# A change to a kernel

A Trainium2 kernel in Tile. Each change is traced through the code before it is run; then its result is given, and at the end why.

## The inputs

The reference program's inputs, by name, type and shape:

~~~text
x: float32 [6250, 256]
src: int32 [100000]
dst: int32 [100000]
L0_gnn_W: float32 [256, 256]
L0_mix_w_qkv: float32 [768, 256, 5]
L0_mix_bn_gamma: float32 [768]
L0_mix_bn_beta: float32 [768]
L0_mix_w_dw: float32 [768, 1, 5]
L0_mix_w_pw: float32 [768, 32, 1]
L0_mix_w_res: float32 [256, 512, 1]
L0_mix_b_res: float32 [256]
L0_ffn_W_gat: float32 [256, 16]
L0_ffn_att_src: float32 [4, 4]
L0_ffn_att_dst: float32 [4, 4]
L0_ffn_b_gat: float32 [16]
L0_ffn_ln_gamma: float32 [16]
L0_ffn_ln_beta: float32 [16]
L0_ffn_W1: float32 [4, 256, 512]
L0_ffn_b1: float32 [4, 512]
L0_ffn_W2: float32 [4, 512, 256]
L0_ffn_b2: float32 [4, 256]
L0_ffn_edge_index: int32 [2, 131072]
L1_gnn_W: float32 [2, 256, 256]
L1_gnn_b: float32 [2, 256]
L1_gnn_resW: float32 [256, 256]
L1_gnn_resb: float32 [256]
L1_mix_w_qkv: float32 [1536, 256]
L1_mix_w_out: float32 [256, 512]
L1_mix_b_out: float32 [256]
L1_ffn_gamma: float32 [256]
L1_ffn_beta: float32 [256]
L1_ffn_Wr: float32 [256, 8]
L1_ffn_br: float32 [8]
L1_ffn_W1: float32 [8, 256, 512]
L1_ffn_b1: float32 [8, 512]
L1_ffn_W2: float32 [8, 512, 256]
L1_ffn_b2: float32 [8, 256]
~~~

## The kernel

This version passes the check below. Parts that the changes do not touch are left out, as marked.

~~~python
import math
from contextlib import ExitStack, nullcontext
from types import SimpleNamespace
import concourse.bass as bass
import concourse.tile as tile
from concourse import mybir
from concourse._compat import with_exitstack
F32 = mybir.dt.float32
F32R = mybir.dt.float32r
BF16 = mybir.dt.bfloat16
I32 = mybir.dt.int32
U16 = mybir.dt.uint16
AF = mybir.ActivationFunctionType
ALU = mybir.AluOpType
AX = mybir.AxisListType
# ... lines 16 to 18 left out
PSUM = bass.MemoryType.PSUM
DRAM = bass.MemoryType.DRAM
P = 128
N = 6250
D = 256
NG = 49
NPAD = NG * P
LAST = N - (NG - 1) * P
NB = NG + 1
# ... lines 28 to 30 left out
ATANH_MAX = 0.5 * math.log((1.0 + MAXN32) / (1.0 - MAXN32))
# ... lines 32 to 38 stand in the diff
def chunks(total, size):
    return [(i, min(size, total - i)) for i in range(0, total, size)]
class Env:
    def __init__(self, ctx, tc):
        self.ctx, self.tc, self.nc = ctx, tc, tc.nc
        self.cp = ctx.enter_context(tc.tile_pool(name="consts", bufs=1))
        self.big = ctx.enter_context(tc.tile_pool(name="big", bufs=1))
        self.sp = ctx.enter_context(tc.tile_pool(name="small", bufs=2))
        self.dp = ctx.enter_context(tc.tile_pool(name="dram", bufs=1, space=DRAM))
        nc, cp = self.nc, self.cp
        self.iota = cp.tile([P, P], F32, name="iota")
        nc.gpsimd.iota(self.iota, pattern=[[1, P]], base=0, channel_multiplier=0,
                       allow_small_or_imprecise_dtypes=True)
        part = cp.tile([P, 1], F32, name="part")
        nc.gpsimd.iota(part, pattern=[[0, 1]], base=0, channel_multiplier=1,
                       allow_small_or_imprecise_dtypes=True)
        self.part = part
        self.ident = cp.tile([P, P], F32, name="ident")
        nc.vector.tensor_scalar(self.ident, self.iota, part, None, op0=ALU.is_equal)
        self.step = cp.tile([P, P], F32, name="step")
        nc.vector.tensor_scalar(self.step, self.iota, -1.0, part, op0=ALU.add, op1=ALU.is_equal)
        nc.vector.tensor_tensor(self.step, self.ident, self.step, op=ALU.subtract)
        nc.vector.tensor_scalar(self.step[:, :1], part, P - 1.0, None, op0=ALU.is_equal)
        nc.vector.tensor_scalar(self.step[:1, :1], self.step[:1, :1], 1.0, None, op0=ALU.add)
        nc.vector.tensor_scalar(self.step, self.step, 0.5, None, op0=ALU.mult)
# ... lines 64 to 66 left out
        nc.vector.tensor_scalar(self.valid, part, float(LAST), None, op0=ALU.is_lt)
# ... lines 68 to 79 left out
        shape = list(like.shape)
# ... lines 81 to 97 left out
        self.tc.keep_in_program_order(self.nc.scalar.preload_act_table_set("natural_log_exp_and_others"))
    def clip_factor(self, out, ss):
        self.rsqrt(out, ss, floor=1e-18, log=True)
        self.nc.vector.tensor_scalar(out, out, ATANH_MAX, 1.0, op0=ALU.mult, op1=ALU.min)
    def stats(self, mv, x):
        st = self.sp.tile([P, 6], F32, tag="bn6", bufs=4, name="bn6")
        self.nc.vector.bn_stats(st, x)
        self.nc.vector.bn_aggr(mv, st)
    def transpose2(self, out, x, pp, tag="tp", dve=False):
        nc = self.nc
        ps = pp.tile([P, 4, P], F32, tag=tag, bufs=2, name="tp")[:, :2]
# ... lines 109 to 133 left out
class Bitonic:
    def __init__(self, e, X, pp, F, streams):
        self.e, self.nc, self.X, self.pp, self.F, self.streams = e, e.nc, X, pp, F, streams
        self.cur = {s: 0 for s in streams}
        self.levels = (F * P - 1).bit_length()
        self.hold = {}
# ... lines 140 to 145 left out
        self.cur[s] = 1 - c
# ... lines 147 to 160 left out
        c, F = k - 7, self.F
# ... lines 162 to 170 left out
        for b0, n in chunks(s[1] - s[0], 4):
            ps = self.pp.tile([P, 512], F32, tag="srt", bufs=2, name="srt_ps")
# ... lines 173 to 180 left out
        self.hold[s] = r
# ... lines 182 to 185 left out
        for ps, b0, n in self.hold[s]:
# ... lines 187 to 193 left out
        D, nb = d // P, self.F // P
        at = {b0 + i: ps[:, i * P : (i + 1) * P] for s in self.streams for ps, b0, n in self.hold[s] for i in range(n)}
# ... lines 196 to 203 left out
    def wide(self, d):
        for s in self.streams:
            a, o = self.swap(s)
        F = self.F
        at = F // (2 * d) * 2 * d
# ... lines 209 to 212 left out
        if at < F:
            m = max(0, F - at - d)
            if m:
# ... lines 216 to 222 stand in the diff
            w += [lambda k=k, c=c, s=s: self.stage(s, 1 << c, k) for k in range(1, 7) for c in range(k - 1, -1, -1)]
            w += stages(s, 6) + [lambda s=s: self.turn(s, 8)]
        for k in range(8, self.levels + 1):
            top = k - 8
# ... lines 227 to 244 stand in the diff
        self.T = self.C + NG * run
        assert self.C % max(run, 1) == 0
        self.F = -(-self.T // P) * P
        nb = self.F // P
        self.streams = [(0, (nb + 1) // 2), ((nb + 1) // 2, nb)]
    def space(self, wp):
        self.X = [wp.tile([P, self.F], F32, name=f"{self.name}_X{i}") for i in range(2)]
    def load_edges(self, t, ap, fill, most):
        nc, C = self.e.nc, self.C
# ... lines 254 to 261 left out
    def prepare(self, wp, key_ap, other_ap, n_act=0):
        e, C, nc = self.e, self.C, self.e.nc
        X = self.X
# ... lines 265 to 280 left out
        nc, C = self.e.nc, self.C
        n_act = n_act // 8 * 8 if n_act < C else C
# ... lines 283 to 286 left out
    def count(self, wp, pp, deg, n_act=0):
        e, C, nc = self.e, self.C, self.e.nc
        n_act = n_act // 8 * 8 if n_act < C else C
        ps = [pp.tile([P, NG], F32, tag="srt", bufs=2, name=f"deg_ps{i}") if m else None
              for i, m in enumerate((n_act, C - n_act))]
# ... lines 292 to 297 left out
            og = wp.tile([P, NG, 8], BF16, tag="og", bufs=2, name="og")
# ... lines 299 to 304 left out
                        ol = wp.tile([P, 4, P], BF16, tag="ola", bufs=2, name="ol")
# ... lines 306 to 308 left out
                ol = wp.tile([P, P, 8], BF16, tag="s_t", bufs=2, name="ol")
# ... lines 310 to 320 left out
                d = pp.tile([P, NG], F32, tag="srt", bufs=2, name="runs_ps")
# ... lines 322 to 329 left out
        at = len(more) / (len(w) + 1)
        mixed, j = [], 0
# ... lines 332 to 343 left out
    def pads(self, wp, pp, deg):
        e, C, T, F, nc = self.e, self.C, self.T, self.F, self.e.nc
        X = self.X[0].bitcast(I32)
        ps = pp.tile([P, NG], F32, tag="srt", bufs=2, name="cnt_ps")
        nc.tensor.matmul(ps, e.ones, deg, start=True, stop=True)
        need_i = wp.tile([P, NG], I32, tag="need_i", name="need_i")
        nc.vector.tensor_scalar(need_i, ps, -1.0, None, op0=ALU.mult)
        nc.vector.tensor_scalar(need_i, need_i, self.run * P - 1, None, op0=ALU.bitwise_and)
        need = wp.tile([P, 2, NG], F32, tag="need", name="need")
        nc.vector.tensor_copy(need[:, 0], need_i)
        for r in range(self.run):
            nc.vector.tensor_scalar(need[:, 1], need[:, 0], -float(r * P), e.part, op0=ALU.add, op1=ALU.is_gt)
            at = wp.tile([P, NG], F32, tag="pad_at", name="pad_at")
            nc.vector.tensor_scalar(at, e.iota[:, :NG], 256.0, -256.0 * NG, op0=ALU.mult, op1=ALU.add)
            nc.vector.tensor_tensor(at, at, need[:, 1], op=ALU.mult)
# ... lines 359 to 366 left out
        nc, C = self.e.nc, self.C
# ... lines 368 to 372 left out
    def mark(self):
        X = self.X[0].bitcast(I32)
# ... lines 375 to 381 stand in the diff
        w += [(lambda i=i: count[i](), 2.0) for i in range(-(-self.C // 8) + 1)]
        if self.run:
            return w + [lambda: self.pads(wp, pp, deg)] + self.sort(pp) + [lambda: self.finish(wp)]
# ... lines 385 to 398 stand in the diff
        self.gidx, self.dl = K, other[:, :T]
        self.gts = wp.tile([1, T], I32, tag=f"{self.name}_lg", name=f"{self.name}_gts")
        nc.vector.tensor_scalar(self.gts, K[:1], 21, 63, op0=ALU.logical_shift_right, op1=ALU.bitwise_and)
        nc.vector.tensor_scalar(dl, K, 13, 255, op0=ALU.logical_shift_right, op1=ALU.bitwise_and)
        nc.vector.tensor_copy(self.dl, dl)
        nc.vector.tensor_scalar(K, K, 8191, None, op0=ALU.bitwise_and)
    def save_rows(self):
        X = self.X[self.net.cur[self.streams[0]]].bitcast(I32)
        self.rows = self.e.dp.tile([1, 1 + self.F * P + 1024], I32, name=f"{self.name}_rows")
        o = self.rows[0, 1 : 1 + self.F * P]
        self.e.nc.sync.dma_start(o.rearrange("(b q j) -> q b j", q=P, j=P), X.rearrange("q (b j) -> q b j", j=P))
    def groups(self, t, engines=(DVE,)):
        n = min(REGS, self.T - t)
        _, regs = self.e.nc.values_load_multi_w_load_instructions(
            self.gts[0:1, t : t + n], engines=list(engines), min_val=0, max_val=NG,
            skip_runtime_bounds_check_because="groups are below 49, or 49 for tiles that are none")
# ... lines 415 to 421 left out
class Tiles:
    run = 1
    def __init__(self, e, wp, kept, kept_g, name, t0, T):
        self.e, self.T = e, T
        t = wp.tile([P, 2, T], F32, name=f"{name}_kept")
        e.nc.sync.dma_start(t, kept[:, :, t0 : t0 + T])
        self.gidx, self.dl = t[:, 0].bitcast(I32), t[:, 1]
        self.gts = wp.tile([1, T], I32, name=f"{name}_gts")
        e.nc.sync.dma_start(self.gts, kept_g[:, t0 : t0 + T])
# ... lines 431 to 437 stand in the diff
    def __init__(self, e, name, n_edges):
        super().__init__(e, name, n_edges)
        self.bins = NG - self.LOW, NG * self.LOW
        self.T = self.C + self.bins[0]
        self.F = -(-(self.C + sum(self.bins)) // P) * P
        self.low0 = self.F - self.C - self.bins[1]
        self.trash = ((self.bins[0] << 21) | (128 << 13) | N)
        cp, dp = e.cp, e.dp
# ... lines 446 to 449 left out
        self.kept_l = dp.tile([P, 2, self.F - self.low0], BF16, name=f"{name}_kept_l")
        self.kept_s = dp.tile([P, self.F - self.low0], F32, name=f"{name}_kept_s")
    def temp(self, wp, shape, dt=I32):
        return wp.tile(shape, dt, tag="s_t", bufs=2, name="s_t")
    def prepare(self, wp, key_ap, other_ap, n_act=0):
        nc, C = self.e.nc, self.C
        key, code = (self.X[i].bitcast(I32)[:, :C] for i in (1, 0))
        t0, t1 = (self.temp(wp, [P, self.F - self.low0])[:, :C] for _ in range(2))
# ... lines 458 to 463 left out
        nc.vector.scalar_tensor_tensor(code, key, 2.0, t0, op0=ALU.mult, op1=ALU.subtract)
# ... lines 465 to 469 left out
        nc.vector.tensor_scalar(t1, oth, 7, None, op0=ALU.arith_shift_right)
# ... lines 471 to 476 left out
        nc.vector.tensor_tensor(t1, t1, code, op=ALU.bitwise_xor)
        nc.vector.tensor_tensor(t1, t1, t0, op=ALU.bitwise_and)
        nc.vector.tensor_tensor(code, code, t1, op=ALU.bitwise_xor)
    def begin_pairs(self, pp):
        self.pairs_ps = pp.tile([self.LOW, NG], F32, tag="srt", bufs=2, name="pairs_ps")
        self.counted = 0
    def end_pairs(self, wp):
        self.pairs = wp.tile([self.LOW, NG], F32, name="pairs")
        self.e.nc.vector.tensor_copy(self.pairs, self.pairs_ps)
    def count_pairs(self, wp, iota8, og, c0, n):
        nc, C = self.e.nc, self.C
        o = wp.tile([P, NG, 8], BF16, tag="og2", bufs=2, name="og2")
# ... lines 489 to 494 left out
    def pads(self, wp, pp, deg):
        e, C, F, nc, L = self.e, self.C, self.F, self.e.nc, self.LOW
        H, B = self.bins[0], sum(self.bins)
        ps = pp.tile([P, 512], F32, tag="srt", bufs=2, name="cnt_ps")
        nc.tensor.matmul(ps[:, :NG], e.ones, deg, start=True, stop=True)
        ps2 = pp.tile([P, 512], F32, tag="srt", bufs=2, name="cnt2_ps")
        for g in range(L):
            sel = wp.tile([L, P], F32, tag="og2", bufs=2, name="pairs_sel")
# ... lines 503 to 505 left out
        ni = wp.tile([P, B], I32, tag="ola", bufs=2, name="bins_i")
# ... lines 507 to 527 left out
        for b0, w in chunks(self.bins[1], P):
# ... lines 529 to 531 left out
        X = self.X[0].bitcast(I32)
# ... lines 533 to 540 left out
        nc, T, low = self.e.nc, self.T, slice(self.low0, self.F)
        K, o = K.bitcast(I32), other.bitcast(I32)
        t0, t1 = (self.temp(wp, [P, self.F - self.low0]) for _ in range(2))
        nc.vector.tensor_scalar(o[:, low], K[:, low], 15, 4095, op0=ALU.logical_shift_right, op1=ALU.bitwise_and)
        same = t1.bitcast(F32)
# ... lines 546 to 554 left out
        K, o, dl = K[:, :T], o[:, :T], other[:, :T]
        nc.vector.tensor_scalar(o, K, 21, 63, op0=ALU.logical_shift_right, op1=ALU.bitwise_and)
        gts = wp.tile([1, T], I32, tag=f"{self.name}_lg", name=f"{self.name}_gts")
# ... lines 558 to 561 left out
        nc.vector.tensor_scalar(K, K, 8191, None, op0=ALU.bitwise_and)
        nc.vector.tensor_scalar(K, K, float(N), None, op0=ALU.min)
# ... lines 564 to 567 left out
        self.main = Tiles(self.e, wp, self.kept, self.kept_g, f"{self.name}_m", 0, self.HIGH_TILES)
    def rest(self, wp):
        return Tiles(self.e, wp, self.kept, self.kept_g, f"{self.name}_r", self.HIGH_TILES, self.T - self.HIGH_TILES)
    def more(self, i):
        return self.e.nc.values_load(self.n_tiles[:, i : i + 1], min_val=0, max_val=self.F,
                                     skip_runtime_bounds_check_because="the sort has as many tiles")
class Pairs:
    def __init__(self, srt):
        self.e, self.srt = srt.e, srt
        self.blocks = srt.e.dp.tile([(srt.F + 1) * P, P], F32, name="pair_blocks")
    def clear(self, wp):
        z = wp.tile([P, P], F32, name="pair_z")
        self.e.nc.vector.memset(z, 0.0)
# ... lines 581 to 607 stand in the diff
                nc.vector.scalar_tensor_tensor(o[:, i], prev[0], same[:, t + i : t + i + 1], s.ps[:, i],
# ... lines 609 to 616 left out
    def sums(self, wp, pp, tag, table, acc):
# ... lines 618 to 634 left out
        def end():
            for k in range(2):
# ... lines 637 to 639 left out
                for i in range(L):
# ... lines 641 to 647 stand in the diff
        self.work = [w if isinstance(w, tuple) else (w, 1.0) for w in work]
        self.per = sum(w for _, w in self.work) / max(steps, 1)
        self.goal = self.done = 0.0
        self.at = 0
    def step(self):
        self.goal += self.per
        while self.at < len(self.work) and self.done + self.work[self.at][1] / 2 <= self.goal + 1e-6:
            f, w = self.work[self.at]
            with self.tc.high_priority(offset=self.ahead) if self.ahead else nullcontext():
                f()
            self.done += w
            self.at += 1
    def finish(self):
        while self.at < len(self.work):
# ... lines 662 to 670 stand in the diff
    for t in range(srt.T):
        with e.tc.high_priority(offset=ahead):
# ... lines 673 to 700 left out
def layernorm_terms(e, name):
    mv = e.cp.tile([P, NG, 2], F32, tag="ln_mv", name=f"{name}_mv")
    rs = e.cp.tile([P, NG], F32, tag="ln_rs", name=f"{name}_rs")
    nb = e.cp.tile([P, NG], F32, tag="ln_nb", name=f"{name}_nb")
    return mv, rs, nb
def layernorm_finish(e, mv, rs, nb):
    e.rsqrt(rs, mv[:, :, 1], bias=EPS)
    e.nc.vector.scalar_tensor_tensor(nb, mv[:, :, 0], -1.0, rs, op0=ALU.mult, op1=ALU.mult)
# ... lines 709 to 920 left out
    def finish(self, c4):
        e, nc = self.e, self.e.nc
        rn = self.wp.tile([P, NG], F32, name="m_rn")
        e.rsqrt(rn, self.ss, floor=1e-30)
        nc.vector.tensor_tensor(c4, self.ss, rn, op=ALU.mult)
        nc.scalar.activation(c4, c4, AF.Tanh)
        nc.vector.tensor_scalar(c4, c4, MAXN, None, op0=ALU.min)
        nc.vector.tensor_tensor(c4, c4, rn, op=ALU.mult)
def layer0_first(e, a, srts, router, pairs):
# ... lines 930 to 936 left out
    table = e.dp.tile([NPAD, D], F32, name="table0")
    mv, rs, nb = layernorm_terms(e, "ln0")
    with e.tc.tile_pool(name="p0", bufs=1) as wp, e.tc.tile_pool(name="p0_ps", bufs=1, space=PSUM) as pp:
        e.signs = Signs(e, wp)
        f = wp.tile([P, NG], F32, name="log_f")
        tscale = wp.tile([P, NG], F32, name="tscale")
        s_src.space(wp)
        s_gat.space(wp)
        mix = Mix0(e, wp, pp, hT, a)
        with e.tc.tile_pool(name="p0a", bufs=1) as w0:
            s_src.prepare(w0, a["src"], a["dst"], s_src.C * 28 // 100)
            router.clear(w0)
            pairs.clear(w0)
            for g0, n in chunks(NG, 4):
                load_nodes(e, acc[:, g0 : g0 + n], a["x"], g0, n)
            nc.vector.memset(acc[:, NG], 0.0)
            w0T = w0.tile([P, 2, D], F32, name="w0")
            nc.sync.dma_start(w0T, a["g0_WT"].rearrange("(k p) o -> p k o", p=P))
            for g in range(NG):
                e.stats(mv[:, g], acc[:, g])
            layernorm_finish(e, mv, rs, nb)
            ss = w0.tile([P, NG], F32, name="xn_ss")
            nc.vector.tensor_tensor(ss, rs, rs, op=ALU.mult)
            nc.vector.scalar_tensor_tensor(ss, mv[:, :, 1], float(D), ss, op0=ALU.mult, op1=ALU.mult)
            logmap_factor(e, w0, f, ss)
            nc.vector.tensor_tensor(rs, rs, f, op=ALU.mult)
            nc.vector.tensor_tensor(nb, nb, f, op=ALU.mult)
            for w in s_src.count(w0, pp, deg_s, s_src.C * 28 // 100):
                w()
            s_src.pads(w0, pp, deg_s)
            nc.vector.tensor_scalar(deg_s, deg_s, 1.0, None, op0=ALU.add)
            e.rsqrt(deg_s, deg_s)
            nc.vector.tensor_scalar(f, f, 0.25, None, op0=ALU.max)
            nc.vector.reciprocal(f, f)
            nc.vector.tensor_tensor(tscale, deg_s, f, op=ALU.mult)
            e.log_table()
            net = Interleave(s_src.sort(pp), 4 * NG)
            for g in range(NG):
                nc.scalar.activation(acc[:, g], acc[:, g], AF.Identity, bias=nb[:, g : g + 1], scale=rs[:, g : g + 1])
                e.transpose2(hT[:, g], acc[:, g], pp, tag="agg")
                net.step()
# ... lines 978 to 987 stand in the diff
            net.finish()
            s_src.finish(wp)
        with e.tc.tile_pool(name="p1", bufs=1, reuse_waits="tile") as w1:
# ... lines 991 to 997 stand in the diff
                x = w1.tile([P, 4, D], F32, tag="m_vv", bufs=2, name="x_in")
                load_nodes(e, x[:, :n], a["x"], g0, n)
                for j in range(n):
                    nc.vector.scalar_tensor_tensor(ft[:, g0 + j], ft[:, g0 + j], c4[:, g0 + j : g0 + j + 1], x[:, j],
                                                   op0=ALU.mult, op1=ALU.add)
    return ft, acc, deg_s
def normalize(e, out, xs, g, rs, nb):
    e.nc.scalar.activation(out, xs[:, g], AF.Identity, bias=nb[:, g : g + 1], scale=rs[:, g : g + 1])
# ... lines 1006 to 1031 left out
class Router:
    CH = 80
    def __init__(self, e, srt):
        self.e, self.srt = e, srt
        self.slots = srt.F * P
        assert srt.n == self.slots
        dram = lambda shape, name: e.dp.tile(shape, F32, name=name)
        self.table = dram([NPAD, 20], "gat_table")
        self.target = dram([NPAD, 4], "gat_target")
        self.at_first = dram([self.slots + NPAD, 4], "gat_first")
        self.sums = dram([self.slots + 1, 24], "gat_sums")
        self.carried = dram([NPAD + 2 * P, 24], "gat_carried")
        self.writes = []
        self.first_i = e.cp.tile([P, NG], I32, name="gat_first_i")
        self.last_i = e.cp.tile([P, NG], I32, name="gat_last_i")
        self.used = e.cp.tile([1, 1], I32, name="gat_used")
    def clear(self, wp):
        nc = self.e.nc
        z = wp.tile([P, 512], F32, name="gat_z")
        nc.vector.memset(z, 0.0)
# ... lines 1052 to 1059 stand in the diff
        v = self.carried[:].rearrange("(p r) c -> p r c", p=P)
        nc.sync.dma_start(v, none[:, None, :].to_broadcast(list(v.shape)))
# ... lines 1062 to 1314 left out
class Experts:
# ... lines 1316 to 1328 left out
    def run(self, xs, yT, gates, g0, n):
# ... lines 1330 to 1340 left out
        for x in range(E + 1):
# ... lines 1342 to 1351 left out
            if prev is not None:
                for j in range(n):
                    ps = pp.tile([P, 512], F32, tag="o", bufs=3, name="o_ps")
                    for hb in range(4):
                        nc.tensor.matmul(ps[:, :D], prev[:, hb, j * P : (j + 1) * P], self.w2[:, 4 * (x - 1) + hb],
                                         start=(hb == 0), stop=(hb == 3))
                    nc.vector.scalar_tensor_tensor(xs[:, g0 + j], ps[:, :D], gates[:, j, x - 1 : x], xs[:, g0 + j],
                                                   op0=ALU.mult, op1=ALU.add)
            prev = hid
def layer_stats(e, xs, name):
    mv, rs, nb = layernorm_terms(e, name)
    for g in range(NG):
        e.stats(mv[:, g], xs[:, g])
    layernorm_finish(e, mv, rs, nb)
    return rs, nb
class Experts0:
    def __init__(self, e, wp, pp, yT, a):
        self.e, self.wp, self.pp, self.yT, self.a = e, wp, pp, yT, a
        nc = e.nc
        self.out = e.dp.tile([NPAD, 4 * D], F32, name="f0_out")
        self.b1 = wp.tile([P, 16], F32, name="f0_b1")
        nc.sync.dma_start(self.b1, a["f0_b1"])
        self.b2 = wp.tile([P, 4, D], F32, name="f0_b2")
        nc.sync.dma_start(self.b2, row_bc(a["f0_b2"].rearrange("x d -> (x d)"), 4 * D))
    def work(self):
        w, old = [], None
        for x in range(4):
            w.append((lambda x=x: self.weights(x), 0.0))
            for g0, n in chunks(NG, 2):
                s = SimpleNamespace(x=x, g0=g0, n=n)
                for hb in range(4):
                    w.append((lambda s=s, hb=hb: self.hidden(s, hb), n))
                    if old is not None and hb % 2 and hb // 2 < old.n:
                        w.append((lambda s=old, j=hb // 2: self.result(s, j), 2.0))
                old = s
        return w + [(lambda s=old, j=j: self.result(s, j), 2.0) for j in range(old.n)]
# ... lines 1388 to 1404 left out
    def result(self, s, j):
        nc = self.e.nc
        ps = self.pp.tile([P, D], F32, tag="o", bufs=2, name="f0_o")
        for hb in range(4):
            nc.tensor.matmul(ps, s.hid[:, hb, j * P : (j + 1) * P], s.w2[:, hb], start=(hb == 0), stop=(hb == 3))
        nc.vector.tensor_tensor(s.y[:, j], ps, self.b2[:, s.x], op=ALU.add)
        if j == s.n - 1:
            nc.sync.dma_start(by_group(self.out, s.g0, s.n)[:, :, s.x * D : (s.x + 1) * D], s.y[:, : s.n])
def layer_stats(e, xs, name):
    mv, rs, nb = layernorm_terms(e, name)
    for g in range(NG):
        e.stats(mv[:, g], xs[:, g])
    layernorm_finish(e, mv, rs, nb)
    return rs, nb
def layer0_second(ctx, e, a, xs, acc, deg_s, router, s_dst, pairs):
    nc = e.nc
    deg_d = e.cp.tile([P, NG], F32, name="deg_d")
    inv_d = e.cp.tile([P, NG], F32, name="inv_d")
    gates = e.cp.tile([P, NG, 4], F32, name="gates0")
    mv, rs, nb = layernorm_terms(e, "ln1")
    yT = acc[:, :NG].rearrange("p g (k n) -> p g k n", k=2)
    wp = ctx.enter_context(e.tc.tile_pool(name="p2", bufs=1))
    with e.tc.tile_pool(name="p2a", bufs=1) as w0, e.tc.tile_pool(name="p2_ps", bufs=1, space=PSUM) as pp:
        router.weights(wp, a)
        ex = Experts0(e, w0, pp, yT, a)
        before = e.tc.tile_pool(name="p2p", bufs=1)
        w1 = before.__enter__()
# ... lines 1432 to 1434 left out
        for g0, n in chunks(NG, 7):
            gs = slice(g0, g0 + n)
            for g in range(g0, g0 + n):
                nc.vector.scalar_tensor_tensor(xs[:, g], acc[:, g], deg_s[:, g : g + 1], xs[:, g],
                                               op0=ALU.mult, op1=ALU.add)
                e.stats(mv[:, g], xs[:, g])
            e.rsqrt(rs[:, gs], mv[:, gs, 1], bias=EPS, log=True)
            nc.vector.scalar_tensor_tensor(nb[:, gs], mv[:, gs, 0], -1.0, rs[:, gs], op0=ALU.mult, op1=ALU.mult)
            for g in range(g0, g0 + n):
                y = w1.tile([P, D], F32, tag="y", bufs=2, name="y")
                normalize(e, y, xs, g, rs, nb)
# ... lines 1446 to 1467 left out
    wp1 = ctx.enter_context(e.tc.tile_pool(name="l1", bufs=1, reuse_waits="tile"))
    pp1 = ctx.enter_context(e.tc.tile_pool(name="l1_ps", bufs=1, space=PSUM))
# ... lines 1470 to 1473 left out
    with e.tc.tile_pool(name="p2t", bufs=1) as w0:
# ... lines 1475 to 1480 left out
        with e.tc.tile_pool(name="p2d", bufs=1, reuse_waits="tile") as w1, e.tc.tile_pool(name="p2d_ps", bufs=1, space=PSUM) as pp:
# ... lines 1482 to 1527 left out
class Conv1:
    def __init__(self, e, wp, pp, a, acc, xs, deg, inv):
        self.e, self.wp, self.pp, self.acc, self.xs, self.deg, self.inv = e, wp, pp, acc, xs, deg, inv
        self.tables = [e.dp.tile([NPAD, D], F32, name=f"table1_{l}") for l in range(2)]
        self.kept = e.dp.tile([NPAD, D], F32, name="kept")
        self.xT = xs.rearrange("p g (k n) -> p g k n", k=2)
        self.kept_xT = e.dp.tile([P, NG * D], F32, name="kept_xT")
        self.w = wp.tile([P, 3, 2, D], F32, name="g1_w")
        e.nc.sync.dma_start(self.w, a["g1_W"].rearrange("(t k p) o -> p t k o", p=P, k=2))
# ... lines 1537 to 1540 left out
    def first(self, g, x):
# ... lines 1542 to 1546 left out
        nc.scalar.activation(self.acc[:, g], ps, AF.Copy, scale=self.deg[:, g : g + 1])
        self.write(0, g)
# ... lines 1549 to 1558 stand in the diff
        self.deg2 = wp.tile([P, NG], F32, name="g1_deg2")
        nc.vector.tensor_tensor(self.deg2, self.deg, self.deg, op=ALU.mult)
# ... lines 1561 to 1569 left out
    def product(self, xT, w, bias):
        nc = self.e.nc
        ps = self.pp.tile([P, D], F32, tag="mm", bufs=2, name="g1_ps")
        for k in range(2):
            nc.tensor.matmul(ps, xT[:, k], w[:, k], start=(k == 0), stop=False)
        r = slice(32 * bias, 32 * bias + 1)
        nc.tensor.matmul(ps, self.e.ones[r], self.bias[r], start=False, stop=True)
        return ps
    def residual(self, l, g):
        nc = self.e.nc
        if l == 0:
            ps = self.product(self.xT[:, g], self.w[:, 2], 0)
            nc.vector.scalar_tensor_tensor(self.acc[:, g], ps, self.inv[:, g : g + 1], self.acc[:, g],
                                           op0=ALU.mult, op1=ALU.add)
        else:
            xT = self.wp.tile([P, 2, P], F32, tag="g1_xT", bufs=2, name="g1_xT")
            self.e.transpose2(xT, self.xs[:, g], self.pp)
            nc.scalar.activation(self.xs[:, g], self.product(xT, self.w[:, 2], 1), AF.Copy)
    def result(self, g):
        e, nc = self.e, self.e.nc
        x = self.wp.tile([P, D], F32, tag="rows", bufs=12, name="g1_x")
        nc.sync.dma_start(x, by_group(self.kept, g, 1)[:, 0])
        xT = self.wp.tile([P, 2, P], F32, tag="g1_xT", bufs=2, name="g1_xT")
        e.transpose2(xT, self.acc[:, g], self.pp)
        ps = self.pp.tile([P, D], F32, tag="mm", bufs=2, name="g1_ps")
        for k in range(2):
            nc.tensor.matmul(ps, xT[:, k], self.w[:, 1, k], start=(k == 0), stop=(k == 1))
# ... lines 1597 to 1605 stand in the diff
        m = wp.tile([P, 2, 16], F32, name="a_wm")
        nc.vector.tensor_reduce(m, self.wkv, axis=AX.X, op=ALU.add)
        nc.vector.tensor_scalar(m, m, 1.0 / 64, None, op0=ALU.mult)
# ... lines 1609 to 1617 stand in the diff
        wp, nc = self.wp, self.e.nc
# ... lines 1619 to 1627 stand in the diff
        for h in range(8):
# ... lines 1629 to 1631 left out
    def normalize(self, s):
        e, nc, st = self.e, self.e.nc, s.st
# ... lines 1634 to 1645 left out
    def matrix(self):
# ... lines 1647 to 1661 left out
        for k in range(2):
            ps = pp.tile([P, 512], F32, tag="kv", bufs=2, name="a_G_ps")
# ... lines 1664 to 1676 stand in the diff
    E = 8
    T = -(-2 * N // P) + 8
    TRASH = NPAD
    def __init__(self, e, wp, a):
        self.e, self.wp, self.a = e, wp, a
        nc, E = e.nc, self.E
        self.w1 = e.dp.tile([E * P, 1028], F32, name="f1_w1")
# ... lines 1684 to 1870 left out
def layer1_first(ctx, e, a, s_dst, conv):
    nc, acc = e.nc, conv.acc
    accf = acc.rearrange("p g d -> p (g d)")
    with ExitStack() as inner:
        wp = inner.enter_context(e.tc.tile_pool(name="l1a", bufs=1, reuse_waits="tile"))
        conv.biases(wp, a)
        conv.wp = wp
        pairs = conv.pairs
        many = s_dst.more(0)
        with e.tc.tile_pool(name="l1r", bufs=1) as w2:
            with e.tc.If(many > s_dst.HIGH_TILES):
                aggregate(e, s_dst.rest(w2), w2, conv.pp, conv.tables[0], accf, bufs=6)
            low = slice(s_dst.low0, s_dst.F - s_dst.LOW_TILES)
# ... lines 1884 to 1910 stand in the diff
            mv, rs, nb = layernorm_terms(e, "ln3")
            e.log_table()
            y = acc[:, :NG]
            def sums(gs):
                for g in range(gs.start, gs.stop):
                    conv.result(g)
                    e.stats(mv[:, g], conv.xs[:, g])
                for g0 in range(gs.start, gs.stop, 4):
                    n = min(4, gs.stop - g0)
                    nc.sync.dma_start(by_group(ex.out, g0, n), conv.xs[:, g0 : g0 + n])
# ... lines 1921 to 1945 left out
def layer1_second(e, ex, out):
    with e.tc.tile_pool(name="l2_ps", bufs=1, space=PSUM) as pp:
        with e.tc.tile_pool(name="l2a", bufs=1, reuse_waits="tile") as wp:
            ex.places(wp, pp)
        with e.tc.tile_pool(name="l2b", bufs=1, reuse_waits="tile") as wp:
# ... lines 1951 to 2009 left out
~~~

## The check

Each version is built for the chip and then run in the instruction-level simulator with its race detector on. The run must end, and the outputs must be finite and agree with the reference within bounds. A version can fail by a data race, a semaphore race, a deadlock, NaN or inf, wrong values, a read of memory that it has not written, or a refusal by the build. The simulator fills memory that was never written with NaN and refuses most reads of bytes that still belong to an earlier tile. Tile gives a tile its slot at its first write; tiles of one tag take their slots in the order in which the code first writes them, while other ready work may be reordered; a deadlock over slots is found when the kernel is built.

## Change 1, to the kernel above

~~~diff
--- before.py
+++ after.py
@@ -32,7 +32,7 @@
 FAR = -1e30
 REGS = 16
 SIGN = -0x80000000
-MAIN = 800
+MAIN = 788
 MARK = 0x20000000
 def row_bc(ap, n):
     return bass.AP(tensor=ap.tensor, offset=ap.offset, ap=[[0, P], [1, n]])
@@ -216,7 +216,7 @@
                 self.minmax(a[:, at : at + m], a[:, at + d : at + d + m], o[:, at : at + m], o[:, at + d : at + d + m])
             end = min(F, at + d)
             self.nc.scalar.activation(o[:, at + m : end], a[:, at + m : end], AF.Copy)
-    def work(self):
+    def work(self, run=0):
         w, S = [], self.streams
         stages = lambda s, top: [lambda c=c: self.stage(s, 1 << c) for c in range(top, -1, -1)]
         for s in S:
@@ -227,18 +227,25 @@
             if top > 6:
                 w.append(lambda top=top: self.first_wide(1 << top))
                 w += [lambda c=c: self.wide(1 << c) for c in range(top - 1, 6, -1)]
+            end = run.bit_length() - 1 if run and k == self.levels else 0
             for s in S:
                 if top > 6:
-                    w += stages(s, 6)
+                    w += stages(s, 6)[: 7 - end]
                 else:
                     w += [lambda s=s, top=top: self.first(s, 1 << top)] + stages(s, top - 1)
+                if run and k == self.levels:
+                    continue
                 w.append(lambda s=s: self.turn(s))
+            if run and k == self.levels:
+                break
             for s in S:
                 w += [lambda s=s: self.first(s, 64)] + stages(s, 5)
                 w.append(lambda s=s, k=k: self.turn(s, k + 1 if k < self.levels else None))
         return w
+ACTN = 70
+EARLY1 = 50
+EARLY4 = 30
 class Sorted:
-    PARTS = 2
     def __init__(self, e, name, n_edges, run=1):
         self.e, self.name, self.n, self.run = e, name, n_edges, run
         self.C = (n_edges + P - 1) // P
@@ -375,7 +382,7 @@
         self.e.nc.vector.tensor_tensor(X, X, self.e.signs.mark.to_broadcast([P, self.F]), op=ALU.bitwise_or)
     def all_work(self, wp, pp, key_ap, other_ap, deg):
         self.streams = [(0, self.F // P)]
-        n_act = self.C // self.PARTS
+        n_act = self.C * ACTN // 100
         w = [(lambda: None, 30.0), lambda: self.prepare(wp, key_ap, other_ap, n_act)]
         count = []
         w.append(lambda: count.extend(self.count(wp, pp, deg, n_act)))
@@ -385,14 +392,10 @@
         return w + [self.mark] + self.sort(pp) + [self.save_rows]
     def sort(self, pp):
         self.net = Bitonic(self.e, self.X, pp, self.F, self.streams)
-        return self.net.work()
+        return self.net.work(self.run)
     def finish(self, wp):
-        nc, T = self.e.nc, self.T
-        K = self.X[self.net.cur[self.streams[0]] ^ 1]
-        for s in self.streams:
-            for ps, b0, n in self.net.hold[s]:
-                nc.scalar.activation(K[:, b0 * P : (b0 + n) * P], ps[:, : n * P], AF.Copy)
-        self.decode(wp, K, self.X[self.net.cur[self.streams[0]]])
+        c = self.net.cur[self.streams[0]]
+        self.decode(wp, self.X[c], self.X[1 - c])
     def decode(self, wp, K, other):
         nc, T = self.e.nc, self.T
         K, dl = K.bitcast(I32)[:, :T], other.bitcast(I32)[:, :T]
@@ -431,7 +434,6 @@
     groups = Sorted.groups
 class Halves(Sorted):
     LOW = 4
-    PARTS = 1
     HIGH_TILES = 592
     LOW_TILES = 320
     FIRST = 48
@@ -581,27 +583,29 @@
         self.e.nc.sync.dma_start(self.blocks[self.srt.F * P :], z)
     def begin(self, wp):
         nc, e = self.e.nc, self.e
-        self.iota = wp.tile([P, P], BF16, name="pair_iota")
-        nc.vector.tensor_copy(self.iota, e.iota)
+        self.iota = wp.tile([P, P, 8], BF16, name="pair_iota")
+        nc.vector.tensor_copy(self.iota, e.iota[:, :, None].to_broadcast([P, P, 8]))
         self.so_far = wp.tile([P, P], F32, name="pair_so_far")
         nc.vector.memset(self.so_far, 0.0)
     def build(self, wp, pp, tag, t0, T, keep):
         nc, srt = self.e.nc, self.srt
-        lanes = wp.tile([P, 2, T], F32, name=f"pair_l{t0}")
+        lanes = wp.tile([P, 2, T], BF16, name=f"pair_l{t0}")
         same = wp.tile([P, T], F32, name=f"pair_s{t0}")
         c = slice(t0 - srt.low0, t0 - srt.low0 + T)
-        nc.gpsimd.dma_start(lanes, srt.kept_l[:, :, c])
+        nc.sync.dma_start(lanes, srt.kept_l[:, :, c])
         nc.sync.dma_start(same, srt.kept_s[:, c])
-        prev = [self.so_far]
+        prev, one = [self.so_far], [None]
         def first(s, t, n):
-            one = wp.tile([P, 2, 4, P], BF16, tag="pair_one", bufs=2, name="pair_one")
-            for i in range(2):
-                for j in range(n):
-                    nc.vector.tensor_scalar(one[:, i, j], self.iota, lanes[:, i, t + j : t + j + 1], None,
-                                            op0=ALU.is_equal)
+            if t % 8 == 0:
+                one[0] = wp.tile([P, 2, P, 8], BF16, tag="pair_one", bufs=2, name="pair_one")
+                m = min(8, T - t)
+                for i in range(2):
+                    nc.vector.tensor_tensor(one[0][:, i, :, :m], self.iota[:, :, :m],
+                                            lanes[:, i, None, t : t + m].to_broadcast([P, P, m]), op=ALU.is_equal)
             s.ps = pp.tile([P, 4, P], F32, tag=tag, bufs=2, name="pair_ps")
             for i in range(n):
-                nc.tensor.matmul(s.ps[:, i], one[:, 0, i], one[:, 1, i], start=True, stop=True)
+                nc.tensor.matmul(s.ps[:, i], one[0][:, 0, :, t % 8 + i], one[0][:, 1, :, t % 8 + i],
+                                 start=True, stop=True)
         def second(s, t, n):
             o = wp.tile([P, 4, P], F32, tag="pair_o", bufs=3, name="pair_o")
             for i in range(n):
@@ -641,7 +645,7 @@
                     nc.tensor.transpose(ps[:, i], o[:, i], self.e.ident)
                 v = acc[:, :L, k * P : (k + 1) * P]
                 nc.vector.tensor_tensor(v, v, ps, op=ALU.add)
-        return [(lambda g=g: step(g), 1.7) for g in range(NG)] + [(end, 1.0)]
+        return [(lambda g=g: step(g), 2.6) for g in range(NG)] + [(end, 2.0)]
 class Interleave:
     def __init__(self, work, steps, tc=None, ahead=0):
         self.tc, self.ahead = tc, ahead
@@ -662,9 +666,9 @@
             with self.tc.high_priority(offset=self.ahead) if self.ahead else nullcontext():
                 self.work[self.at][0]()
             self.at += 1
-def aggregate(e, srt, wp, pp, table, acc, works=(), bufs=8, ahead=1500, lag=0):
+def aggregate(e, srt, wp, pp, table, acc, works=(), bufs=8, ahead=1500, lag=0, early=0):
     nc = e.nc
-    il = [Interleave(list(w), srt.T, e.tc, first) for w, first in works]
+    il = [Interleave(list(w), srt.T - early, e.tc, first) for w, first in works]
     split = table.shape[1] == 2 * D
     dt = F32R if split else F32
     regs, done = None, []
@@ -978,10 +982,10 @@
             mix.batchnorm(acc, w0, net.step)
             for g in range(NG):
                 net.step()
-                ps = pp.tile([P, 512], F32, tag="mm", bufs=1, name="t0_ps")
+                ps = pp.tile([P, D], F32, tag="x", bufs=2, name="t0_ps")
                 for k in range(2):
-                    nc.tensor.matmul(ps[:, :D], hT[:, g, k], w0T[:, k], start=(k == 0), stop=(k == 1))
-                nc.scalar.activation(acc[:, g], ps[:, :D], AF.Copy, scale=tscale[:, g : g + 1])
+                    nc.tensor.matmul(ps, hT[:, g, k], w0T[:, k], start=(k == 0), stop=(k == 1))
+                nc.scalar.activation(acc[:, g], ps, AF.Copy, scale=tscale[:, g : g + 1])
                 if g % 4 == 3 or g == NG - 1:
                     g0, n = g // 4 * 4, g % 4 + 1
                     nc.sync.dma_start(by_group(table, g0, n), acc[:, g0 : g0 + n])
@@ -991,7 +995,7 @@
             mix.wp = w1
             gat = s_gat.all_work(w1, pp, a["edges"][1], a["edges"][0], deg_g) + [lambda: router.places(w1, pp, deg_g)]
             aggregate(e, s_src, w1, pp, table, acc.rearrange("p g d -> p (g d)"),
-                      ((gat, 400), (mix.work(), 0)), bufs=6)
+                      ((gat, 400), (mix.work(), 0)), bufs=6, early=EARLY1)
             mix.finish(c4)
             ft = hT.rearrange("p g k n -> p g (k n)")
             for g0, n in chunks(NG, 4):
@@ -1052,8 +1056,8 @@
         v = self.at_first[: self.slots].rearrange("(p a r) c -> p a (r c)", p=P, r=P)
         for i in range(v.shape[1]):
             nc.sync.dma_start(v[:, i], z)
-        v = self.sums[P * MAIN : self.slots].rearrange("(p a r) c -> p a (r c)", p=P, r=16)
-        nc.sync.dma_start(v, z[:, None, : 16 * 24].to_broadcast(list(v.shape)))
+        v = self.sums[P * MAIN : self.slots].rearrange("(p a r) c -> p a (r c)", p=P, r=4)
+        nc.sync.dma_start(v, z[:, None, : 4 * 24].to_broadcast(list(v.shape)))
         none = wp.tile([P, 24], F32, name="gat_none")
         nc.vector.memset(none, 0.0)
         nc.vector.memset(none[:, :4], FAR)
@@ -1549,10 +1553,16 @@
     def keep(self, g0, n):
         self.e.nc.sync.dma_start(self.kept_xT[:, g0 * D : (g0 + n) * D].rearrange("p (g d) -> p g d", d=D),
                                  self.xs[:, g0 : g0 + n])
+    def again(self, wp, g):
+        xT = wp.tile([P, 2, P], F32, tag="a_xT", bufs=3, name="a_xT")
+        self.e.nc.sync.dma_start(xT.rearrange("p k n -> p (k n)"), self.kept_xT[:, g * D : (g + 1) * D])
+        return xT
     def second(self, g):
         nc, acc = self.e.nc, self.acc
-        nc.vector.tensor_scalar(self.xs[:, g], acc[:, g], self.deg[:, g : g + 1], 0.0, op0=ALU.mult, op1=ALU.max)
-        nc.scalar.activation(acc[:, g], acc[:, g], AF.Relu, scale=self.deg2[:, g : g + 1])
+        if g % 5 < 2:
+            nc.scalar.activation(acc[:, g], acc[:, g], AF.Relu, scale=self.deg2[:, g : g + 1])
+        else:
+            nc.vector.tensor_scalar(acc[:, g], acc[:, g], self.deg2[:, g : g + 1], 0.0, op0=ALU.mult, op1=ALU.max)
         self.write(1, g)
     def biases(self, wp, a):
         nc = self.e.nc
@@ -1597,9 +1607,10 @@
         nc.vector.scalar_tensor_tensor(self.xs[:, g], ps, self.deg[:, g : g + 1], self.xs[:, g],
                                        op0=ALU.mult, op1=ALU.add)
         nc.vector.scalar_tensor_tensor(self.xs[:, g], self.xs[:, g], 0.0, x, op0=ALU.max, op1=ALU.add)
+ATT = 36
 class Attend1:
-    def __init__(self, e, wp, keep, pp, conv, a):
-        self.e, self.wp, self.pp, self.conv, self.a = e, wp, pp, conv, a
+    def __init__(self, e, wp, conv, a):
+        self.e, self.wp, self.conv, self.a = e, wp, conv, a
         nc = e.nc
         self.wkv = wp.tile([P, 2, 16, 64], F32, tag="a_wkv", name="a_wkv")
         nc.sync.dma_start(self.wkv.rearrange("p k h d -> p k (h d)"), a["a_wkvT"].rearrange("(k p) o -> p k o", p=P))
@@ -1609,9 +1620,10 @@
         nc.vector.tensor_tensor(self.wkv, self.wkv, m[:, :, :, None].to_broadcast([P, 2, 16, 64]), op=ALU.subtract)
         self.dots = wp.tile([P, 4, P], F32, name="a_dots")
         nc.vector.memset(self.dots, 0.0)
-        self.G = keep.tile([P, 2, D], F32, name="a_G")
-    def work(self):
-        s = [SimpleNamespace(g=g) for g in range(NG)]
+        self.G = wp.tile([P, 2, D], F32, name="a_G")
+    def work(self, pp, groups, again=False):
+        self.pp = pp
+        s = [SimpleNamespace(g=g, again=again) for g in groups]
         stages = (lambda s: self.features(s, 0), lambda s: self.features(s, 1), self.normalize, self.products)
         return staged([tuple(lambda s=s, f=f: f(s) for f in stages) for s in s], (2.2, 2.2, 1.0, 1.2))
     def features(self, s, j):
@@ -1619,9 +1631,10 @@
         if j == 0:
             s.kv = wp.tile([P, 2, 512], F32, tag="a_kv", bufs=3, name="a_kv")
             s.st = wp.tile([P, 3, 16], F32, tag="a_st", bufs=3, name="a_st")
+            s.xT = self.conv.again(wp, s.g) if s.again else self.conv.xT[:, s.g]
         ps = self.pp.tile([P, 512], F32, tag="kv", bufs=2, name="a_ps")
         for k in range(2):
-            nc.tensor.matmul(ps, self.conv.xT[:, s.g, k],
+            nc.tensor.matmul(ps, s.xT[:, k],
                              self.wkv[:, k, 8 * j : 8 * j + 8].rearrange("p h d -> p (h d)"),
                              start=(k == 0), stop=(k == 1))
         nc.scalar.activation(s.kv[:, j], ps, AF.Copy)
@@ -1664,13 +1677,11 @@
             for i in range(4):
                 nc.tensor.matmul(ps[:, :D], wq[:, i, k * P : (k + 1) * P], m1[:, i], start=(i == 0), stop=(i == 3))
             nc.vector.tensor_copy(self.G[:, k], ps[:, :D])
-    def result(self, wp, g):
-        conv, nc = self.conv, self.e.nc
+    def result(self, g):
+        conv, nc, wp = self.conv, self.e.nc, self.wp
         x = wp.tile([P, D], F32, tag="a_x", bufs=3, name="a_x")
         nc.sync.dma_start(x, by_group(conv.kept, g, 1)[:, 0])
-        xT = wp.tile([P, 2, P], F32, tag="a_xT", bufs=3, name="a_xT")
-        nc.sync.dma_start(xT.rearrange("p k n -> p (k n)"), conv.kept_xT[:, g * D : (g + 1) * D])
-        ps = conv.product(xT, self.G, 2)
+        ps = conv.product(conv.again(wp, g), self.G, 2)
         nc.vector.tensor_tensor(x, x, ps, op=ALU.add)
         nc.sync.dma_start(by_group(conv.kept, g, 1)[:, 0], x)
 class Experts1:
@@ -1884,27 +1895,32 @@
             with e.tc.If(s_dst.more(1) > s_dst.LOW_TILES):
                 for f, _ in pairs.build(w2, conv.pp, "tp", low.start, low.stop - low.start, True):
                     f()
+        mid = ExitStack()
+        att = Attend1(e, mid.enter_context(e.tc.tile_pool(name="att", bufs=1, reuse_waits="tile")), conv, a)
         with e.tc.tile_pool(name="l1b", bufs=1) as w2, e.tc.tile_pool(name="l1b_ps", bufs=1, space=PSUM) as p2:
-            att = Attend1(e, w2, wp, p2, conv, a)
             e.log_table()
             work = blend(pairs.build(w2, conv.pp, "tp", low.stop, s_dst.LOW_TILES, False),
-                         att.work(),
+                         att.work(p2, range(ATT)),
                          [(lambda g=g: conv.residual(0, g), 1.3) for g in range(NG)],
                          [(lambda c=c: conv.keep(*c), 0.0) for c in chunks(NG, 7)])
-            work += pairs.sums(w2, conv.pp, "tp", conv.tables[0], acc) + [(att.matrix, 6.0)]
+            work += pairs.sums(w2, conv.pp, "tp", conv.tables[0], acc)
             aggregate(e, s_dst.main, wp, conv.pp, conv.tables[0], accf, ((work, 0),), bufs=12, lag=6)
         for g in range(NG):
             conv.second(g)
+        for g in range(NG):
+            nc.vector.tensor_scalar(conv.xs[:, g], acc[:, g], conv.inv[:, g : g + 1], None, op0=ALU.mult)
         ex = Experts1(e, ctx.enter_context(e.tc.tile_pool(name="f1", bufs=1, side="right", reuse_waits="tile")), a)
         with e.tc.tile_pool(name="l1q", bufs=1) as w2:
             with e.tc.If(many > s_dst.HIGH_TILES):
                 aggregate(e, s_dst.rest(w2), w2, conv.pp, conv.tables[1], accf, bufs=6)
         with e.tc.tile_pool(name="l1d", bufs=1) as w2, e.tc.tile_pool(name="l1d_ps", bufs=1, space=PSUM) as p2:
-            work = pairs.sums(w2, p2, "kv", conv.tables[1], acc)
-            work += [(lambda g=g: att.result(w2, g), 1.3) for g in range(NG)]
+            work = att.work(p2, range(ATT, NG), True) + [(att.matrix, 6.0)]
+            work += pairs.sums(w2, p2, "kv", conv.tables[1], acc)
+            work += [(lambda g=g: att.result(g), 1.3) for g in range(NG)]
             work += [(lambda g=g: conv.residual(1, g), 1.7) for g in range(NG)] + [lambda: ex.router(w2, p2)]
             work += [(lambda x=x: ex.weights(w2, p2, x), 1.0) for x in range(ex.E)]
-            aggregate(e, s_dst.main, wp, conv.pp, conv.tables[1], accf, ((work, 0),), bufs=12, lag=6)
+            aggregate(e, s_dst.main, wp, conv.pp, conv.tables[1], accf, ((work, 0),), bufs=12, lag=6, early=EARLY4)
+        mid.close()
         ex.second_weights(ctx.enter_context(e.tc.tile_pool(name="f1w", bufs=1, side="right", reuse_waits="tile")))
         with (e.tc.tile_pool(name="l1e", bufs=1, reuse_waits="tile") as w2,
               e.tc.tile_pool(name="l1e_ps", bufs=1, space=PSUM) as p2):
~~~

### Trace

1. Hunks in diff order.
- `MAIN` 800 to 788: row bounds of the DRAM table `sums`.
- `Bitonic.work(run)`: for a nonzero run, the last level stops before `turn` and drops the `end` smallest column stages.
- `ACTN`, `EARLY1`, `EARLY4` are added and `PARTS` goes; `n_act = self.C * ACTN // 100`.
- `finish` reads `X[c]`, no longer PSUM `hold`.
- `Halves` loses `PARTS = 1`.
- `Pairs.build`: BF16 lanes, one-hots for 8 tiles at once, a sync-queue load.
- `sums` weights, and `early` in `aggregate`.
- `t0_ps` moves from tag `mm` to tag `x`, bufs 2.
- `Router.clear` uses r=4.
- `again`, and a new `second`.
- `Attend1` takes its own pool `att`, and its work is split at group 36.
- `layer1_first` recomputes `xs` and reorders work.

2. `MAIN`. Does the rearrange still divide? `F` is a multiple of 128, so with F=896 the rows per partition are 896-788=108 = 27*4; with F=1024, 236 = 59*4. The source is `z[:, None, : 4 * 24]`, 96 of 512 columns. Both divide. Readers of `MAIN` in the router are left out.

3. The cut sort. Before `turn`, a stage with distance `1 << c` acts on columns, so a column holds 128 consecutive ranks in some order. With run=1, `end` is 0 and `stages(s, 6)[:7]` keeps all seven stages; with run=2, `end` is 1 and only distance 1 is dropped, leaving pairs of columns as sets. `pads` fills each group to `self.run * P - 1` masked, so such a set has one group. Does anything need order inside a tile? `self.gts` takes row 0, which any row can serve in a uniform tile; one-hot sums ignore order. In the last level the omitted `turn` pair would have restored the same orientation, so `X[c]` has tiles as columns. Run 0 takes neither `continue` nor `break`, and `save_rows` is unaffected.

4. `finish`. Do two streams agree on `cur`? `wide` swaps every stream and each stream gets the same number of stages, so `cur[streams[0]]` serves both. `X[1 - c]` is only scratch for `decode`. This holds on the printed lines.

5. `n_act` for `Halves`. Before, `PARTS = 1` made `n_act = self.C`; for `Sorted` it was C//2. Now both get 70 percent. `Halves.prepare` is overridden, but no override of `count` is printed, so `Sorted.count` serves: `n_act = n_act // 8 * 8 if n_act < C else C`, and
`ps = [pp.tile([P, NG], F32, tag="srt", bufs=2, name=f"deg_ps{i}") if m else None for i, m in enumerate((n_act, C - n_act))]`.
Formerly C - n_act was 0, so `Halves` had one `deg_ps`. Now, taking C=782 as a consistent example, n_act is 547, rounded to 544, and the other part is 238 columns: two `deg_ps` tiles.

6. Who else holds `srt` during this count? `begin_pairs` writes `self.pairs_ps = pp.tile([self.LOW, NG], F32, tag="srt", bufs=2, name="pairs_ps")` and `self.counted = 0`. `count_pairs(self, wp, iota8, og, c0, n)` takes the `og` of a counting chunk, and `og` is `tag="og", bufs=2`, so it must run chunk by chunk with the count. Its accumulator stays open until `end_pairs` copies it. Live tiles: before, `deg_ps0` and `pairs_ps`, two in two slots; after, `deg_ps0`, `deg_ps1` and `pairs_ps`, three in two slots.

7. Can one be released early? The two degree parts are combined by `at = len(more) / (len(w) + 1)` and `mixed, j = [], 0`, which reads as an interleaving of two lists of chunks; the body is left out. First trips under that reading: one degree tile takes slot 0, `pairs_ps` takes slot 1, the first chunk of the other part needs a third slot. Slot 0 is released only after the last chunk of its part is accumulated and read; slot 1 only after pairs of all chunks, including the blocked part's. Blocked chunks keep `og` tiles, and after two of them both `og` slots are held, so the first part cannot reach its last chunk either. A middle trip is never reached. That is a cycle over slots, which the build finds. If the parts ran one after the other, an early evacuation of `deg_ps0` could break it; that order is not printed. The size of `pp`'s `srt` tag does not change: every printed call has `bufs=2`.

8. Operands of the vector part for `Halves`: `ol` is `[P, P, 8]` BF16 in tag `s_t`, 2048 bytes, beside `temp` of `[P, F - low0]` I32 in the same tag. The slot is already the larger one, so no space fault arises here.

9. `Pairs.build`. `first` is given t in steps of 4 presumably: at t=0 eight one-hots are built, at t=4 the same `one[0]` is read at columns 4 to 7, and at t=8 a new tile is written. T=320 ends exactly at t=316. The tile is written before its reads, and two buffers suffice since only `first` reads it. `lanes` and `kept_l` are both BF16, so the sync queue performs no cast; the Trainium skill ties casting to GpSimd only. Values to 128 are exact in BF16. The matmul operands have free step 8 and partitions from dim 0, which is legal.

10. `t0_ps`: `[P, D]` F32 is 1 KiB, under one bank. Whether tag `x` adds banks depends on `Mix0`, left out.

11. `second` and `xs`. `acc` becomes relu of `deg2` times acc, then `xs = acc * inv`. `residual` multiplies by `inv` beside a deg-scaled table, which fits inv = 1/deg, so `xs` equals the former relu of deg times acc. The loop precedes the rest and main aggregates in program order, so acc is read unmodified; the WAR against earlier `xT` reads is a tracked tile dependency.

12. `Attend1`. Groups 0 to 35 read `conv.xT`; 36 to 48 read `again`, from `kept_xT`, which `conv.keep` fills for all groups in the first blend, ahead of the new `xs` loop. `a_xT` has three buffers; a group holds one across two feature stages. `matrix` comes before `result`, so `G` is written first. `att.pp` is set by each `work(p2, ...)` call. `att` opens before `l1b` and closes after `l1d`, so pools nest. Space totals involve left-out tiles and cannot be formed.

13. `early`: `srt.T - early` is 592-30=562 for the main tiles, positive, and later steps find the list exhausted, so `finish` is unaffected.

14. Ranking. Step 7 is the only fault found: removing `PARTS = 1` puts three accumulating tiles in two `srt` slots while `s_dst` counts. It is met at build, before any value is computed. The reservation is the left-out order of `mixed` and the call sites of `begin_pairs`. Forecast: a deadlock over slots.

Verdict before the run: it deadlocks (chance of passing: 30 in 100).

### Result

The version deadlocked.

~~~text
DeadlockException: Deadlock detected!
Tile ol_21330 (needed by I-21331, InstTensorTensor from kernel.py::317) is waiting for a slot of tag 's_t' of pool 'p2b' (bufs=2); all of that tag's slots are held by ol_20957, ol_21164.
Tile deg_ps1_20807 (needed by I-20959, InstMatmult from kernel.py::302) is waiting for a slot of tag 'srt' of pool 'p2_ps' (bufs=2); all of that tag's slots are held by deg_ps0_20806, pairs_ps_20810.
Tile og_21203 (needed by I-21204, InstTensorTensor from kernel.py::306) is waiting for a slot of tag 'og' (without tag= or offset=, a tile's tag is its name) of pool 'p2b' (bufs=2); all of that tag's slots are held by og_20945, og_21152.
Tile ol_21271 (needed by I-21272, InstActivation from kernel.py::313) is waiting for a slot of tag 'ola' of pool 'p2b' (bufs=2); all of that tag's slots are held by ol_21215, ol_21224.
Tile og2_21320 (needed by I-21321, InstTensorTensor from kernel.py::491) is waiting for a slot of tag 'og2' (without tag= or offset=, a tile's tag is its name) of pool 'p2b' (bufs=2); all of that tag's slots are held by og2_21205, og2_21261.
If the tiles on a line above must be live at the same time, raise bufs= for their tag or give some of them another tag.
  line 2022, in kernel: with _tile.TileContext(nc, schedule_with_timeline_sim=True) as tc:
~~~

## Trying a fix

Step 7 of the trace found this fault: `deg_ps1_20807` waits for tag `srt` of `p2_ps`, held by `deg_ps0_20806` and `pairs_ps_20810`. The `og`, `s_t`, `ola` and `og2` lines are the chunks queued behind it. `Halves` needs its whole count in one part again, without further PSUM.

~~~diff
--- before.py
+++ after.py
@@ -247,4 +247,5 @@
 EARLY4 = 30
 class Sorted:
+    act_percent = ACTN
     def __init__(self, e, name, n_edges, run=1):
         self.e, self.name, self.n, self.run = e, name, n_edges, run
@@ -383,5 +384,5 @@
     def all_work(self, wp, pp, key_ap, other_ap, deg):
         self.streams = [(0, self.F // P)]
-        n_act = self.C * ACTN // 100
+        n_act = self.C * self.act_percent // 100
         w = [(lambda: None, 30.0), lambda: self.prepare(wp, key_ap, other_ap, n_act)]
         count = []
@@ -435,4 +436,5 @@
 class Halves(Sorted):
     LOW = 4
+    act_percent = 100
     HIGH_TILES = 592
     LOW_TILES = 320
~~~

For `Halves`, `self.C * 100 // 100` is exactly `self.C`, so `C - n_act` is 0, `deg_ps1` is not made, and `deg_ps0` and `pairs_ps` fit the two slots as before the change. `Sorted` keeps 70 percent. No space is added. The remaining risk is a later fault that the deadlock hid: the new `att` pool, the larger `pair_one` and `pair_iota` tiles, or left-out readers of `MAIN`. A pass is somewhat likelier than not. Chance of passing: 66 in 100.

The patched version passed the check.

The run confirms that one part for `Halves` ends the deadlock, and no fault behind it shows in the check; the patched version was not run on a chip. The patch cures the fault and gives up the 70 percent split for `Halves`, while `Sorted` keeps it in `all_work`. "Needs its whole count in one part" is too strong: even without further PSUM, the two parts could run one after the other, with `deg_ps0` copied out before the first write of `deg_ps1`. That was not tried.

## Why change 1 failed

The deciding rule, given in the check's text as to the first write and borne out by the message, is that a tile takes its slot at its first write, and a later tile of the tag waits for a release when all of that tag's slots are held. Before the change `PARTS = 1` protected these lines: `C - n_act` was 0 for `Halves`, so its degree count and its pair count made two accumulators for two slots.

On a chip. The build stops while the instructions are being ordered, so no program exists and nothing reaches a chip.

The trace in hindsight. The forecast was right, by the real cause. Step 6 decided it by counting the live accumulators against `bufs=2`; step 7 named the cycle, including the two held `og` slots that the message shows. The example in step 5 recounts: 782 * 70 // 100 = 547, rounded to 544, leaving 238.

Step 7 rested on left-out lines: the order of `mixed` and the place of `begin_pairs`. The message settles that doubt, since both degree parts were in progress with the pair accumulator live.

Step 11 guessed that `inv` is 1/deg. The deadlock settled nothing on it; the patched version's outputs agree with the reference within bounds, which fits the guess without testing it alone. Step 4 is wrong to call `X[1 - c]` only scratch: `decode` also keeps a result there, by `self.dl = other[:, :T]`. The patched version passed with it, so no fault follows.

The trace named no second fault, and the run showed none.

To carry over. When a change splits one PSUM accumulation into two that run interleaved, count every accumulator of that tag live at once in each subclass, including ones the subclass opens, against `bufs`. The same count serves for tiles of any tag; more of them than `bufs` is a deadlock only where no slot can be released before the waiting tile's first write. A class constant that is deleted may have been what kept that count down.
